# A change to a kernel

A Trainium2 kernel in raw Bass. Each change is traced through the code before it is run; then its result is given, and at the end why.

## The inputs

From the reference program:

~~~python
kernel_name = 'mk_perceiver_d2_seqx_r2_5acb4f'
~~~

The reference program's inputs, by name, type and shape:

~~~text
x: float32 [32, 32, 512]
ctx_1024: float32 [32, 257, 512]
L0_xattn_Wq: float32 [512, 512]
L0_xattn_bq: float32 [512]
L0_xattn_Wk: float32 [512, 512]
L0_xattn_bk: float32 [512]
L0_xattn_Wv: float32 [512, 512]
L0_xattn_bv: float32 [512]
L0_xattn_Wo: float32 [512, 512]
L0_xattn_bo: float32 [512]
L0_attn_Wq: float32 [512, 512]
L0_attn_Wk: float32 [512, 512]
L0_attn_Wv: float32 [512, 512]
L0_attn_gate_w: float32 [512, 512]
L0_attn_gate_b: float32 [512]
L0_attn_p_w: float32 [512, 512]
L0_attn_p_b: float32 [512]
L0_attn_out_w: float32 [512, 512]
L0_attn_out_b: float32 [512]
L0_attn_clock_w: float32 [512, 16]
L0_attn_clock_b: float32 [16]
L0_attn_ln1_g: float32 [512]
L0_attn_ln1_b: float32 [512]
L0_attn_ln2_g: float32 [512]
L0_attn_ln2_b: float32 [512]
L0_attn_mlp_w1: float32 [512, 2048]
L0_attn_mlp_b1: float32 [2048]
L0_attn_mlp_w2: float32 [2048, 512]
L0_attn_mlp_b2: float32 [512]
L0_ffn_Wg: float32 [512, 2048]
L0_ffn_bg: float32 [2048]
L0_ffn_Wu: float32 [512, 2048]
L0_ffn_bu: float32 [2048]
L0_ffn_Wd: float32 [2048, 512]
L0_ffn_bd: float32 [512]
L0_ffn_Wq: float32 [512, 512]
L0_ffn_keys: float32 [4, 64, 2, 64]
L0_ffn_down_embed: float32 [2048, 512]
L0_ffn_up_embed: float32 [2048, 512]
L1_xattn_ln_g: float32 [512]
L1_xattn_ln_b: float32 [512]
L1_xattn_Wq: float32 [512, 1024]
L1_xattn_Wkv: float32 [512, 2048]
L1_xattn_Wm: float32 [512, 1024]
L1_xattn_Wo: float32 [1024, 512]
L1_xattn_bo: float32 [512]
L1_attn_A: float32 [128]
L1_attn_Wb: float32 [512, 128]
L1_attn_bb: float32 [128]
L1_attn_Wc: float32 [128, 512]
L1_attn_bc: float32 [512]
L1_attn_Wd: float32 [512, 512]
L1_attn_bd: float32 [512]
L1_attn_Wdelta: float32 [512, 128]
L1_attn_bdelta: float32 [128]
L1_ffn_fast_b: float32 [16, 16]
L1_ffn_w_fc: float32 [2048, 512]
L1_ffn_w_proj: float32 [512, 2048]
L1_ffn_u: float32 [2048, 16]
L1_ffn_v: float32 [16, 512]
L1_ffn_gate: float32 []
~~~

## The kernel

This version passes the check below. Parts that the changes do not touch are left out, as marked.

~~~python
import numpy as np
import concourse.bass as bass
from concourse import mybir
from contextlib import ExitStack
B, L, D = 32, 32, 512
N = B * L
M = 257
KT_ = D // 128
TT = N // 128
C2 = N // 512
F = 2048
NQ = F // 512
# ... lines 13 to 76 left out
def perceiver(nc, dram, out):
# ... lines 78 to 83 left out
    with ctx:
# ... lines 85 to 104 left out
        with ExitStack() as until_last:
            def shared(name, shape):
                return until_last.enter_context(nc.sbuf_tensor(name, shape, f32))
            Y = shared("Y", [128, 4, N])
            XN = shared("XN", [128, 4, N])
            H = shared("H", [128, 2, 4, N])
# ... lines 111 to 174 left out
        def region(spec, base=R, limit=RN):
            got, at = {}, 0
            for name, shape in spec:
# ... lines 178 to 181 left out
                elif len(shape) == 3:
# ... lines 183 to 188 left out
        act_bank_full, act_bank_free = sem("act_bank_full"), sem("act_bank_free")
        dve_bank_full, dve_bank_free = sem("dve_bank_full"), sem("dve_bank_free")
# ... lines 191 to 206 left out
        S = {n: sem(n) for n in (
            "b_ckln", "b_clock", "b_gsp", "b_gcs", "b_gcp", "b_pdif", "b_pexp", "b_sq", "b_rn", "b_cos",
# ... lines 209 to 224 left out
        turn = [0]
        def plan(name, src, slots=None):
            if slots is None:
                s = turn[0] % 6
                turn[0] += 1
# ... lines 230 to 236 left out
        for n_, w in (("aq", "L0_xattn_Wq"), ("ak", "L0_xattn_Wk"), ("av", "L0_xattn_Wv"), ("ao", "L0_xattn_Wo"),
                      ("bv", "L0_attn_Wv"), ("bq", "L0_attn_Wq"), ("bk", "L0_attn_Wk"), ("bg", "L0_attn_gate_w"),
                      ("bp", "L0_attn_p_w"), ("bo", "L0_attn_out_w")):
            plan(n_, rows4(w))
        pieces, piece_no = [], {}
        def plan_split(name, src):
            plan(name, src, turn[0] % 2)
            turn[0] += 1
# ... lines 245 to 247 left out
        turn[0] = 0
# ... lines 249 to 262 left out
        expert_slots = iter([(turn[0] + i) % 2 for i in range(2)] + [2, 3, 4, 5] + [(turn[0] + i) % 2 for i in range(2)])
# ... lines 264 to 279 left out
        def W(name):
            return arena[:, slot_of[name], :, :]
# ... lines 282 to 285 left out
        xtm, ctm = XN[:, :, :].rearrange("p a b -> p (a b)").rearrange("p (t d) -> p t d", t=8), \
            Y[:, :, :].rearrange("p a b -> p (a b)").rearrange("p (t d) -> p t d", t=8)
        ctxT32 = Y
        VA = H[:, 0].rearrange("p a b -> p (a b)").rearrange("p (t d) -> p t d", t=8)
# ... lines 290 to 294 left out
        RB = region([("v", (8, 16, 33)), ("ot", (4, N)), ("reset", (1, N)), ("ck", (1, N)), ("p", (4, 256)), ("p2", (1, N)),
                     ("out", (8, 128)), ("rg", (1, N)), ("cw", (4, 16)), ("t", (2, N)), ("pm", (1, 32)), ("lg", (1, N))])
        RC = region([("sim", (8, 512)), ("kb", (4, 128)), ("Tx", (8, PH, 32)), ("Ex", (8, PH, 32)), ("Ry", (8, PH, 64)),
                     ("Ey", (8, PH, 64)), ("eq", (1, 2048)), ("s", (4, 512)), ("xv", (1, 8)),
                     ("pj", (2, 512)), ("tv", (8, 8)), ("ti", (8, 8)), ("cand", (PH, 64)), ("rep", (PH, 64)),
                     ("t8", (PH, 8)), ("na", (PH, 8)), ("z", (1, 4)), ("rz", (1, 4)), ("ge", (PH, 8)), ("rs", (PH, 8)),
                     ("sd", (8, 64)), ("sel", (PH, 64))])
        RT = RC
        CWQ = XN[:, 2:4].rearrange("p a b -> p (a b)").rearrange("p (k n) -> p k n", k=4)
        hid_raw = R[:, 16384:16384 + 1024].rearrange("p (i n) -> p i n", i=2)
        SJ = [H[:, 0], H[:, 1], XN]
        R2 = R[:, 10304:14400]
        RD = region([("tail", (8, 128)), ("vtail", (1, 1024)), ("pt", (4, 512))], base=R2, limit=4096)
        RD["vt"] = Y[:, :, :]
        kts = [R[:, 5152 * i:5152 * i + 5152].rearrange("p (o i m) -> p o i m", o=8, i=2) for i in range(2)]
        last_rows = R[:, 9248:10272]
        RDm = region([("m256", (8, 32))], base=R[:, 14400:15592], limit=1192)
        RDa = region([("p", (4, 612)), ("kv", (2, 8, 64))], base=arena[:, 2:4, :, :].rearrange("p s a b -> p (s a b)"), limit=4096)
        XNf = XN[:, :, :].rearrange("p a b -> p (a b)")
        RDx = region([("o", (8, CT)), ("q", (2, 8, 64)), ("ptail", (1, 512)), ("aot", (2, 256))], base=XNf, limit=4096)
        OUT1 = RDx["o"]
        stage_out = [R[:, 5152:5152 + 4096].rearrange("p (b o t) -> p b o t", b=PAIRS, o=4),
# ... lines 317 to 322 stand in the diff
        ct_first = arena[:, 3, :, :].rearrange("p k (b m) -> p k b m", b=2)
        def batch_keys(bb):
            keys = kts[bb // 2 % 2].rearrange("p o i m -> p o (i m)")
            return keys[:, :, 289 * (bb % 2):289 * (bb % 2) + 289]
        def probs(bb, g, a, n):
            at_ = 320 * (bb % 2) + (a + 33 if bb % 2 else a)
            return RDa["p"][:, g, at_:at_ + n]
        tail = RD["tail"].rearrange("p o (i m) -> p o i m", i=2)
        RE = region([("dl", (1, N)), ("bb", (1, N)), ("z", (2, N)), ("t", (2, N)), ("reset", (1, N)), ("hh", (1, N)),
                     ("wc", (1, 512))])
        RE["sh"] = R[:, 13544:13544 + N].rearrange("p (b l) -> p b l", l=L)
        RF = region([("z", (1, N)), ("z2", (1, N)), ("r", (4, 512))])
        vT = R[:, 9216:9280].rearrange("p (k n) -> p k n", k=4)
        u_raw, u_row, proj_row = R[:, 14568:16616], R[:, 16616:17128], R[:, 17128:17640]
        sum_in = [R[:, 14656:15168], arena[:, 2:4, :, :].rearrange("p s a b -> p (s a b)")[:, 3472:3984]]
        SCALE = region([("sums", (2, 16)), ("total", (1, 4)), ("s", (1, 20)), ("rs", (1, 20))], base=scales, limit=80)
        e_delta_b = H[:, 0, 2, :].rearrange("p (k n) -> p k n", k=4)
        e_d = H[:, 0, 0:2, :].rearrange("p a b -> p (a b)").rearrange("p (k n) -> p k n", k=4)
        up_raw = [H[:, 1, 0:2, :].rearrange("p a b -> p (a b)").rearrange("p (k n) -> p k n", k=4),
                  H[:, 1, 2:4, :].rearrange("p a b -> p (a b)").rearrange("p (k n) -> p k n", k=4),
                  R[:, 9448:11496].rearrange("p (k n) -> p k n", k=4), R[:, 11496:13544].rearrange("p (k n) -> p k n", k=4)]
        BLOCKS = [("fp", 0), ("ff", 0), ("ff", 1), ("fp", 1), ("fp", 2), ("ff", 2), ("ff", 3), ("fp", 3)]
# ... lines 345 to 361 left out
        LNS = [dict(src=XT, dst=XN, z=one(rows(RB["ot"])), double=True, plain=True, g="L0_attn_ln1_g", b="L0_attn_ln1_b"),
               dict(src=Y, dst=XN, z=one(R[:, 8320:12416].rearrange("p (t d) -> p t d", t=TT)), double=False, plain=False,
                    g="L0_attn_ln2_g", b="L0_attn_ln2_b"),
               dict(src=XT, dst=Y, z=one(R[:, 4608:8704].rearrange("p (t d) -> p t d", t=TT)), double=False, plain=False, g=None, b=None),
               dict(src=XT, dst=XN, z=halves(rows(Y), R[:, 5152:9248].rearrange("p (t d) -> p t d", t=TT)), double=True, plain=False,
                    g="L1_xattn_ln_g", b="L1_xattn_ln_b"),
               dict(src=XT, dst=Y, z=halves(R[:, 0:4096].rearrange("p (t d) -> p t d", t=TT), rows(XN)), double=False, plain=False, g=None, b=None),
# ... lines 369 to 374 left out
        def ch(c):
            return slice(512 * c, 512 * c + 512)
        def cs(cc):
            return slice(CT * cc, CT * cc + CT)
        def tl(t):
            return slice(128 * t, 128 * t + 128)
        block = ctx.enter_context(nc.Block())
        @block.tensor
        def _(pe):
            stage = [0]
            mm = nc.tensor.matmul
# ... lines 386 to 390 left out
            def open_act(key):
                u = UA.new(key)
                if u >= 4:
                    pe.wait_ge(act_bank_free, u - 3)
                return UA.banks[u % 4]
# ... lines 396 to 400 left out
            def on_act(key):
                pe.wait_ge(act_bank_free, UA.at[key] + 1)
            def on_dve(key):
                pe.wait_ge(dve_bank_free, UV.at[key] + 1)
            def weight(name):
                pe.wait_ge(slot_full[slot_of[name]], 16 * load_no[name])
# ... lines 407 to 410 left out
            def linear(bank, w, cols_, x, xc, more=False):
                for k in range(4):
                    last = mm(bank, w[:, k, cols_], x[:, k, xc], start=(k == 0), stop=(k == 3 and not more))
                return last
            def token_rows(l, c):
                for t in range(4 * c, 4 * c + 4):
                    b = open_dve(("lt", l, t)) if c else open_act(("lt", l, t))
# ... lines 418 to 420 left out
            def features(l, c, key="feat"):
                if c:
                    on_dve(("lt", l, 7))
                else:
                    on_act(("lt", l, 3))
                for k in range(4):
                    b = open_act((key, l, c, k))
# ... lines 428 to 430 left out
            def three(bank, highs, lows, first=True, last=True):
                for k in range(4):
                    for i, (a, b_) in enumerate(((highs[0], highs[1]), (lows[0], highs[1]), (highs[0], lows[1]))):
                        done = mm(bank, a(k), b_(k), start=(first and k == 0 and i == 0), stop=(last and k == 3 and i == 2))
# ... lines 435 to 437 left out
            for t in range(TT):
                b = open_act(("ldk", t))
                for k in range(4):
                    last = mm(b[:, tl(k)], ctm[:, t, tl(k)], tab("dft"), start=True, stop=True)
                last.then_inc(act_bank_full, 1)
            for t in range(TT):
                pe.wait_ge(xn_tile, t + 1)
                b = open_dve(("ldq", t))
                for k in range(4):
                    last = mm(b[:, tl(k)], xtm[:, t, tl(k)], tab("dft"), start=True, stop=True)
                last.then_inc(dve_bank_full, 1)
            pe.wait_ge(S["a_blo"], 1)
            on_act(("ldk", TT - 1))
            for t in range(TT):
                on_dve(("ldq", t))
                for i, (name, high, low) in enumerate((("qf", lq_high, lq_low), ("kf", lk_high, lk_low))):
                    pe.wait_ge(S["a_wlo"], i + 1)
                    b = open_dve((name, t)) if i else open_act((name, t))
                    mm(b[:, :], dc_r[:, :], bias_parts[:, i, :], start=True, stop=False)
# ... lines 457 to 461 left out
            def values_of(t):
                pe.wait_ge(S["a_clo"], t // 4 + 1)
                b = open_act(("av", t))
# ... lines 465 to 470 left out
            mm(b[0:32, 0:32], RA["cx"].rearrange("p a b -> p (a b)"), tab("corr"), start=True, stop=True
# ... lines 472 to 475 left out
            on_act(("av", TT - 1))
            pe.wait_ge(mt_ready, 1)
            for c in range(C2):
                for k in range(4):
                    b = open_act(("agg", c, k))
                    for t in range(4 * c, 4 * c + 4):
                        last = mm(b[:, tl(t % 4)], VA[:, t, tl(k)], RA["mt"][:, t, :], start=True, stop=True)
                    last.then_inc(act_bank_full, 1)
            pe.wait_ge(S["a_wlo"], 4)
            for c in range(C2):
                on_act(("agg", c, 3))
# ... lines 487 to 498 left out
            def project_half(w, o, c):
                b = open_act((w, o, c))
                linear(b[:, :], W(w), tl(o), XN, ch(c)).then_inc(act_bank_full, 1)
            def project(o, names):
                for w in names:
                    for c in range(C2):
                        project_half(w, o, c)
            pe.wait_ge(in_small, 48)
            for c in range(C2):
                if c:
                    features(0, c)
                    weight("bp")
                    project_half("bp", 0, 0)
                normed(pe, 0, c)
                b = open_act(("clock", c))
                for k in range(4):
                    last = mm(b[0:16, :], RB["cw"][:, k, :], XN[:, k, ch(c)], start=(k == 0), stop=(k == 3))
                last.then_inc(act_bank_full, 1)
                weight("bg")
                project_half("bg", 0, c)
            for w in ("bq", "bk"):
                weight(w)
            def clocks(o):
                pe.wait_ge(S["b_clock"], C2)
                for c in range(C2):
                    b = open_dve(("ck", o, c))
                    mm(b[:, :], tab("expand", 16)[:, tl(o)], RB["ck"][0:16, 0, ch(c)], start=True, stop=True
                       ).then_inc(dve_bank_full, 1)
            def rotations(o):
                for i, w in enumerate(("bq", "bk")):
                    for c in range(C2):
                        on_act((w, o, c))
                        b = open_dve(("r" + w, o, c))
                        mm(b[:, :], tab("rot"), H[:, 0, i, ch(c)], start=True, stop=True).then_inc(dve_bank_full, 1)
            def norm_sums(o):
                pe.wait_ge(S["b_sq"], 4 * (o + 1))
                b = open_act(("n", o))
                for s_ in range(4):
                    for i in range(2):
                        for c in range(C2):
                            j = 32 * (2 * i + c)
                            last = mm(b[j:j + 32, 0:128], tab("head_sum")[:, 12 - 4 * s_:44 - 4 * s_], H[:, 0, 2 + i, tl(4 * c + s_)],
                                      start=(s_ == 0), stop=(s_ == 3), tile_position=(0, j), skip_group_check=True)
                last.then_inc(act_bank_full, 1)
            def norm_spread(o):
                pe.wait_ge(S["b_rn"], o + 1)
                for c in range(C2):
                    two = [open_dve(("n", o, i, c)) for i in range(2)]
                    for s_ in range(4):
                        for i in range(2):
                            j = 32 * (2 * i + c)
                            last = mm(two[i][:, tl(s_)], tab("expand")[j:j + 32, tl(s_)], norms[j:j + 32, :], start=True, stop=True,
                                      tile_position=(j, 0))
                            if s_ == 3:
                                last.then_inc(dve_bank_full, 1)
            def gate_unit(o, c):
                b = open_dve(("bg", o, c))
                linear(b[:, :], W("bg"), tl(o), XN, ch(c)).then_inc(dve_bank_full, 1)
            def scores(o):
                heads = [open_act(("s", o, h)) for h in range(4)]
                for i in range(4):
                    for h in range(4):
                        hp = slice(32 * h, 32 * h + 32)
                        mm(heads[h][32 * i:32 * i + 32, 0:256].rearrange("p (x n) -> p x n", x=TT), tab("ident")[hp, hp],
                           tab("causal")[hp, :].unsqueeze(1).to_broadcast([32, TT, 32]), start=True, stop=False,
                           tile_position=(32 * h, 32 * i), skip_group_check=True)
                for tt in range(TT):
                    if tt == 4 and o < 2:
                        gate_unit(o + 2, 0)
                    if tt % 4 == 0:
                        on_dve(("n", o, 1, tt // 4))
                    for i in range(4):
                        tok = slice(128 * tt + 32 * i, 128 * tt + 32 * i + 32)
                        for h in range(4):
                            hp = slice(32 * h, 32 * h + 32)
                            last = mm(heads[h][32 * i:32 * i + 32, 32 * tt:32 * tt + 32], H[hp, 0, 1, tok], H[hp, 0, 0, tok],
# ... lines 575 to 584 stand in the diff
                        tt = 2 * u + t
                        for h in range(4):
                            for i in range(4):
                                r = slice(32 * i, 32 * i + 32)
                                last = mm(b[r, 33 * (4 * t + h):33 * (4 * t + h) + 33], RB["p"][r, h, 32 * tt:32 * tt + 32],
                                          RB["v"][r, tt, 4 * o + h, :], start=True, stop=True, tile_position=(32 * i, 32 * i))
                    last.then_inc(dve_bank_full, 1)
            def turn(o):
                on_dve(("pv", o, 3))
                for hf in range(2):
                    b = open_act(("turn", o, hf))
                    for t in range(4):
# ... lines 597 to 608 stand in the diff
                last.then_inc(act_bank_full, 1)
            free_after_act("bv")
            project(1, ("bg",))
            pe.wait_ge(S["n_plain"], TT)
            for c in range(C2):
                features(0, c, "plain")
            project(1, ("bp",))
            norm_spread(0)
            for o in range(4):
                if o < 3:
                    clocks(o + 1)
                scores(o)
                if o < 2:
                    gate_unit(o + 2, 1)
                if o:
                    turn(o - 1)
                if o < 3:
                    project(o + 1, ("bq", "bk"))
# ... lines 627 to 645 stand in the diff
            features(1, 0)
            on_dve(("bo", 3, 1))
            token_rows(1, 1)
            end_stage(ahead=True)
            def split_linear(b, name, o, high, low, c, new=False):
                n = piece_no[(name, o)]
                pe.wait_ge(S["w_low"], n + 1)
                for k in range(4):
                    if new:
                        pe.wait_ge(S["x_low"], 4 * c + k + 1)
                    wh, wl = piece_high[:, n % PIECES, k, :], piece_low[:, n % PIECES, k, :]
                    for i, (w_, x_) in enumerate(((wh, high), (wh, low), (wl, high))):
                        last = mm(b[:, :], w_, x_[:, k, ch(c)], start=(k == 0 and i == 0), stop=(k == 3 and i == 2))
                return last
            def down(name, j, ready, first, then=None):
                for c in range(C2):
                    pe.wait_ge(ready, first + 8 * j + (4 * c + 4 if (name, j) == ("b2", 0) else 7 + c))
                    for o in range(4):
                        b = open_dve((name, j, c, o))
                        split_linear(b, (name, j), o, hid_high, hid_low, c).then_inc(dve_bank_full, 1)
                        if c == C2 - 1:
# ... lines 667 to 670 left out
            for j in range(NQ):
                for o, c in b1_order(j):
                    b = open_act(("b1", j, o, c))
# ... lines 674 to 684 left out
            for c in range(C2):
                normed(pe, 2, c)
                for o in range(4):
                    if (o, c) == (3, 0):
                        features(2, 1)
                    b = open_act(("cq", o, c))
                    linear(b[:, :], CWQ, tl(o), Y, ch(c)).then_inc(act_bank_full, 1)
            on_act(("cq", 3, C2 - 1))
            pe.wait_ge(S["c_kb"], 16)
            for t in range(TT):
                b = open_act(("sim", t))
                for j in range(4):
                    last = mm(b[:, tl(j)], H[:, 0, j, tl(t)], RC["kb"][:, j, :], start=True, stop=True)
                last.then_inc(act_bank_full, 1)
            pe.wait_ge(S["x_low"], 5 * C2)
            for j in range(NQ):
                for o in range(4):
                    for c in range(C2):
                        b = open_act(("cg", j, o, c))
# ... lines 704 to 712 left out
            def factors_in(n):
                j, t = n // TT, n % TT
                if t == 0:
                    weight(("ce", j))
                b = open_act(("ce", j, t))
                linear(b[:, :], W(("ce", j)), tl(t % 4), Y, ch(t // 4)).then_inc(act_bank_full, 1)
# ... lines 719 to 727 left out
            def factors_out(n):
                j, t = n // TT, n % TT
                if t == 0:
                    weight(("cf", j))
                if n >= STEPS - 4:
                    on_dve(("pt", j, t))
                elif t % 4 == 0:
                    on_dve(("pt", j, t + 3))
                b = open_dve(("cf", j, t))
                if n >= STEPS - 4:
                    for o in range(4):
                        last = linear(b[:, tl(o)], W(("cf", j)), tl(o), SJ[j % 3], tl(t))
                    last.then_inc(dve_bank_full, 1)
                else:
                    linear(b[:, :], W(("cf", j)), tl(t % 4), SJ[j % 3], ch(t // 4)).then_inc(dve_bank_full, 1)
# ... lines 743 to 746 left out
            for n in range(STEPS):
# ... lines 748 to 754 left out
                elif n >= LAG:
# ... lines 756 to 764 left out
            def memory(pr, units):
                pe.wait_ge(S["d_clo"], pr + 1)
                for o in units:
                    b = open_dve(("mem", pr, o)) if o in (2, 3) else open_act(("mem", pr, o))
                    for k in range(4):
                        wh, wl = wmh[:, o // 4, k, tl(o % 4)], wml[:, o // 4, k, tl(o % 4)]
                        for n_, (w_, c_) in enumerate(((wh, cth), (wh, ctl), (wl, cth))):
                            last = mm(b[:, :].rearrange("p (a c) -> p a c", a=2), w_, c_[:, k, :, :],
                                      start=(k == 0 and n_ == 0), stop=(k == 3 and n_ == 2))
                    last.then_inc(dve_bank_full if o in (2, 3) else act_bank_full, 1)
            def last_memory():
                on_act(("mrow", 1))
                b = open_act("m256")
# ... lines 778 to 780 left out
            def projections():
                for g_, (w, half) in enumerate(GROUPS):
                    for c in range(C2):
                        if g_ == 0:
                            pe.wait_ge(S["d_xlo"], c + 1)
                        for o in range(4):
                            n = 4 * g_ + o
                            pe.wait_ge(S["d_plo"], n + 1)
                            b = open_act((w, half, o, c))
                            for k in range(4):
                                wh, wl = dp_high[:, o, k, :], dp_low[:, o, k, :]
                                for i, (w_, x_) in enumerate(((wh, dx_high), (wh, dx_low), (wl, dx_high))):
                                    last = mm(b[:, :], w_, x_[:, k, ch(c)], start=(k == 0 and i == 0), stop=(k == 3 and i == 2))
# ... lines 794 to 796 left out
                            elif n == 1:
# ... lines 798 to 806 left out
            def attention_scores(bb):
                tk = slice(32 * (bb % 2), 32 * (bb % 2) + 32)
                for half in range(2):
                    two = [open_act(("sc", bb, 2 * half + par)) for par in range(2)]
                    for c in range(4):
                        for par in range(2):
                            rows = slice(64 * par, 64 * par + 64)
                            last = mm(two[par][32 * c:32 * c + 32, 0:289], RDx["q"][rows, bb // 2 % 2, 4 * half + c, tk],
# ... lines 815 to 817 left out
            def out_rows(pr):
                on_dve(("pv", 2 * pr + 1))
                b = open_act(("ot", pr))
# ... lines 821 to 824 left out
            def prob_blocks(bb):
                on_act(("sc", bb, 3))
# ... lines 827 to 836 left out
            def weighted(bb):
# ... lines 838 to 840 left out
                def part(lhs, rhs, first, row, stop):
                    for g in range(4):
                        for c in range(4):
                            a = 128 * (4 * (g // 2) + c) + 64 * (g % 2)
                            last = mm(b[32 * c:32 * c + 32, 64 * g:64 * g + 64], lhs[:, 128 * g + 32 * c:128 * g + 32 * c + 32],
# ... lines 846 to 859 left out
            for h in range(2):
                b = open_act(("mrow", h))
                for k in range(4):
                    for i, (c_, w_) in enumerate(((last_high, wmh), (last_low, wmh), (last_high, wml))):
                        last = mm(b[0:32, :], c_[:, k, :], w_[:, h, k, :], start=(k == 0 and i == 0), stop=(k == 3 and i == 2))
# ... lines 865 to 867 left out
            def output(cc):
                for h in range(2):
                    weight(("dw", h))
                for o in range(4):
                    b = open_dve(("dw", cc, o))
                    for k in range(8):
                        last = mm(b[:, 0:CT], W(("dw", k // 4))[:, k % 4, tl(o)], OUT1[:, k, :], start=(k == 0), stop=(k == 7))
                    last.then_inc(dve_bank_full, 1)
            for pr in range(PAIRS):
# ... lines 877 to 881 left out
                on_act(("mem", pr, OT1 - 1))
# ... lines 883 to 897 left out
                if pr and pr % (CB // 2) == 0:
                    on_act(("ot", pr - 1))
# ... lines 900 to 912 left out
            on_act(("ot", PAIRS - 1))
# ... lines 914 to 923 left out
            def scale_row(key, at_):
                pe.wait_ge(S["f_rs"], 1)
                b = open_dve(("rs", key))
                for o in range(4):
                    last = mm(b[:, tl(o)], SCALE["rs"][:, 0, at_ + o:at_ + o + 1].to_broadcast([128, 128]), tab("ident"),
# ... lines 929 to 931 left out
            for c in range(C2):
# ... lines 933 to 935 left out
                b = open_act(("dl", c))
                linear(b[:, :], e_delta_b, slice(0, 128), Y, ch(c)).then_inc(act_bank_full, 1)
# ... lines 938 to 940 left out
            for c in range(C2):
                b = open_dve(("bb", c))
                linear(b[:, :], e_delta_b, slice(128, 256), Y, ch(c)).then_inc(dve_bank_full, 1)
            pe.wait_ge(S["e_wd"], 16)
            pe.wait_ge(in_small, 112)
            def ed_first(o, c):
                b = open_dve(("ed", o, c))
                linear(b[:, :], e_d, tl(o), Y, ch(c), more=True)
                return b
            def ed_then(b, o, c):
                mm(b[:, :], RE["wc"][:, 0, tl(o)], RE["hh"][:, 0, ch(c)], start=False, stop=True).then_inc(dve_bank_full, 1)
# ... lines 952 to 967 left out
            def low_rank_in(c):
                on_act(("feat", 5, c, 3))
                pe.wait_ge(S["f_vlo"], 1)
                b = open_act(("z", c))
                for k in range(4):
                    for i, (v_, y_) in enumerate(((0, Yh), (0, Yl), (1, Yh))):
                        last = mm(b[0:16, :], v_parts[:, v_, k, :], y_[:, k, ch(c)], start=(k == 0 and i == 0), stop=(k == 3 and i == 2))
                last.then_inc(act_bank_full, 1)
            def low_rank_mix(c):
                on_act(("z", c))
                b = open_act(("z2", c))
                mm(b[0:LR, :], FB, RF["z"][0:16, 0, ch(c)], start=True, stop=True).then_inc(act_bank_full, 1)
            low_rank_in(0)
            low_rank_mix(0)
            def f_up_main(j, c, o):
                b = open_act(("ff", j, c, o))
                for k in range(4):
                    for part in (Yh, Yl):
                        mm(b[:, :], block_tern(("ff", j))[:, k, tl(o)], part[:, k, ch(c)], start=(k == 0 and part is Yh), stop=False)
                return b
            def f_up_low_rank(b, j, c, o):
                mm(b[:, :], UT[:, 512 * j + 128 * o:512 * j + 128 * o + 128], Z2[:, ch(c)],
                   start=False, stop=True).then_inc(act_bank_full, 1)
            def f_up(j, c, outs=range(4)):
                pe.wait_ge(S["f_tern"], BLOCKS.index(("ff", j)) + 1)
                for o in outs:
                    b = f_up_main(j, c, o)
                    if j == 0:
                        on_act(("z2", c))
                    f_up_low_rank(b, j, c, o)
            def f_down(j, c):
                pe.wait_ge(S["f_tern"], BLOCKS.index(("fp", j)) + 1)
                pe.wait_ge(S["f_lo"], 8 * j + 4 * c + 4)
                for o in range(4):
                    b = open_dve(("fp", j, c, o))
                    for k in range(4):
                        for part in (Hh, Hl):
                            last = mm(b[:, :], block_tern(("fp", j))[:, k, tl(o)], part[:, k, ch(c)],
# ... lines 1006 to 1027 left out
            def step(ins):
                ins.then_inc(step_sem, 1)
                steps[0] += 1
                eng.wait_ge(step_sem, steps[0])
# ... lines 1032 to 1035 left out
        def _(act):
            end_stage, step = common(act, act_step)
            fn = nc.scalar.activation
            def unit(key):
                u = UA.at[key]
                act.wait_ge(act_bank_full, u + 1)
                return UA.banks[u % 4]
            def copy_out(dst, src):
                fn(dst, src, ACT.Copy).then_inc(act_bank_free, 1)
# ... lines 1045 to 1059 left out
            def features(l, c, dst=None, key="feat"):
                spec = LNS[l]
                for k in range(4):
# ... lines 1063 to 1066 left out
                    else:
                        copy_out(x, b[:, :])
            def split_high(n):
                if n < len(pieces):
# ... lines 1071 to 1074 left out
                    fn(piece_high[:, n % PIECES], W(name)[:, :, tl(o)], ACT.Copy).then_inc(S["w_high"], 1)
            def first_weight_high(i):
                name = ("aq", "ak", "av", "ao")[i]
                act.wait_ge(slot_full[slot_of[name]], 16 * load_no[name])
                fn(first_high_of(i), W(name), ACT.Copy).then_inc(S["a_whi"], 1)
# ... lines 1080 to 1095 left out
            for t in range(TT):
# ... lines 1097 to 1099 left out
                copy_out(RA["qs"][:, t % 2, :], b[:, :])
# ... lines 1101 to 1103 left out
                elif t in (3, 4):
                    first_weight_high(t - 1)
            copy_out(VA[:, 0, :], unit(("av", 0))[:, :])
# ... lines 1107 to 1109 left out
            for t in range(1, TT):
                copy_out(VA[:, t, :], unit(("av", t))[:, :])
# ... lines 1112 to 1116 left out
            deviations(0, 0)
            features(0, 0)
            end_stage()
            def gate_half(o, c):
                fn(gate_buf[o % 2][:, ch(c)], unit(("bg", o, c))[:, :], ACT.Identity, bias=col("L0_attn_gate_b", o)
                   ).then_inc(act_bank_free, 1)
            def power_half(o, c):
                b = unit(("bp", o, c))
                fn(p_buf[o % 2][:, ch(c)], b[:, :], ACT.Identity, bias=col("L0_attn_p_b", o)).then_inc(act_bank_free, 1)
            deviations(0, 1)
            for c in range(C2):
                if c:
                    features(0, c)
                    power_half(0, 0)
                b = unit(("clock", c))
                fn(RB["ck"][0:16, 0, ch(c)], b[0:16, :], ACT.Identity, bias=col("clock_b", 0, 16)).then_inc(act_bank_free, 1)
                gate_half(0, c)
            act.wait_ge(act_bank_free, UA.at[("clock", C2 - 1)] + 1)
            def log1pexp(z, t, done):
                step(fn(t, z, ACT.Abs))
                step(fn(t, t, ACT.Exp, scale=-1.0))
# ... lines 1138 to 1146 stand in the diff
                    vrow(("bg", o, C2 - 1))
                if o:
                    act.wait_ge(S["b_gcs"], o)
                log1pexp(gate_buf[o % 2], RB["lg"][:, 0, :], S["b_gsp"])
            def powers_in(o):
                for c in range(0 if o else 1, C2):
                    power_half(o, c)
            def gates_exp(o):
                act.wait_ge(S["b_gcs"], o + 1)
                fn(gate_buf[o % 2], RB["t"][:, 1, :], ACT.Exp).then_inc(S["b_gcp"], 1)
                act.wait_ge(S["b_pdif"], o + 1)
                fn(p_buf[o % 2], p_buf[o % 2], ACT.Exp).then_inc(S["b_pexp"], 1)
            def queries_keys(o):
                for i, w in enumerate(("bq", "bk")):
                    for c in range(C2):
# ... lines 1162 to 1168 stand in the diff
            gates_in(0)
            powers_in(0)
# ... lines 1171 to 1181 stand in the diff
                    gates_exp(o + 1)
                for h in range(4):
                    b = unit(("s", o, h))
                    fn(RB["p"][:, h, :], b[:, 0:256], ACT.Exp, scale=32 ** -0.5).then_inc(act_bank_free, 1)
                if o:
# ... lines 1187 to 1195 stand in the diff
                fn(xn_high[:, k, ch(c)], XN[:, k, ch(c)], ACT.Copy).then_inc(S["x_high"], 1)
            def inputs(c):
                for k in range(4):
                    b = unit(("feat", 1, c, k))
                    fn(XN[:, k, ch(c)], b[:, :], ACT.Identity, scale=col(LNS[1]["g"], k), bias=col(LNS[1]["b"], k)
                       ).then_inc(act_bank_free, 1)
                    if k:
                        normed_high(c, k - 1)
                normed_high(c, 3)
            warm()
            deviations(1, 0)
            split_high(0)
            split_high(1)
            inputs(0)
            end_stage()
            for n in range(2, 4):
                split_high(n)
            deviations(1, 1)
            for j in range(NQ):
                for i, (o, c) in enumerate(b1_order(j)):
                    n = 8 * j + i
# ... lines 1217 to 1236 left out
            for c in range(C2):
                for o in range(4):
                    if (o, c) == (3, 0):
                        features(2, 1)
                    copy_out(H[:, 0, o, ch(c)], unit(("cq", o, c))[:, :])
            for c in range(C2):
                fn(y_high[:, :, ch(c)], Y[:, :, ch(c)], ACT.Copy).then_inc(S["x_high"], 1)
            for t in range(TT):
                copy_out(RC["sim"][:, t, :], unit(("sim", t))[:, :])
# ... lines 1246 to 1311 left out
            for h in range(2):
                act.wait_ge(slot_full[slot_of[("dm", h)]], 16 * load_no[("dm", h)])
                fn(wmh[:, h], W(("dm", h)), ACT.Copy).then_inc(S["d_whi"], 1)
# ... lines 1315 to 1324 left out
            def memory(pr, units):
                for o in units:
                    if pr == 1:
                        act.wait_ge(spilled[0], 16 * len(GROUPS) // 2)
                    copy_out(kts[pr % 2][:, o, :, 0:256], unit(("mem", pr, o))[:, :].rearrange("p (i m) -> p i m", i=2))
            def d_piece_high(n):
                if n < 4 * len(GROUPS):
# ... lines 1332 to 1335 left out
                    fn(dp_high[:, n % 4], W(name)[:, :, tl(n % 4)], ACT.Copy).then_inc(S["d_phi"], 1)
# ... lines 1337 to 1347 left out
            def out_rows(pr):
                b = unit(("ot", pr))
                at_ = 64 * (pr % (CB // 2))
                copy_out(OUT1[:, :, at_:at_ + 64].rearrange("p o (i q) -> p i o q", i=2),
# ... lines 1352 to 1362 left out
            for h in range(2):
                copy_out(last_rows[0:32, ch(h)], unit(("mrow", h))[0:32, :])
            for g_, (w, half) in enumerate(GROUPS):
                if g_ >= 2:
                    act.wait_ge(spilled[g_ % 2], 16 * (g_ // 2))
                elif g_ == 1:
                    act.wait_ge(S["d_xlo"], C2)
                for c in range(C2):
                    for o in range(4):
                        copy_out(stage_out[g_ % 2][:, 8 * c:8 * c + 8, o, :],
# ... lines 1373 to 1375 left out
                        elif 4 * g_ + o == 1:
                            copy_out(RDm["m256"], unit("m256")[:, 0:256].rearrange("p (o b) -> p o b", o=8))
# ... lines 1378 to 1436 left out
            copy_out(RF["z"][0:16, 0, ch(0)], unit(("z", 0))[0:16, :])
# ... lines 1438 to 1455 left out
            copy_out(RF["z"][0:16, 0, ch(1)], unit(("z", 1))[0:16, :])
# ... lines 1457 to 1470 left out
        def _(dve):
            end_stage, step = common(dve, dve_step)
            v = nc.vector
            def unit(key):
                u = UV.at[key]
                dve.wait_ge(dve_bank_full, u + 1)
                return UV.banks[u % 4]
            def on_act(key):
                dve.wait_ge(act_bank_free, UA.at[key] + 1)
# ... lines 1480 to 1517 left out
            def split_low(n):
                if n < len(pieces):
                    name, o = pieces[n]
                    dve.wait_ge(S["w_high"], n + 1)
                    v.tensor_tensor(piece_low[:, n % PIECES], W(name)[:, :, tl(o)], piece_high[:, n % PIECES].bitcast(f32),
# ... lines 1523 to 1533 left out
            def first_weight_low(i):
                dve.wait_ge(S["a_whi"], i + 1)
                v.tensor_tensor(first_low[:, i], W(("aq", "ak", "av", "ao")[i]), first_high_of(i).bitcast(f32), ALU.subtract
# ... lines 1537 to 1564 left out
            for t in range(TT):
                on_act(("qf", t))
# ... lines 1567 to 1573 left out
                elif t in (3, 4):
# ... lines 1575 to 1614 left out
            reset = RB["reset"]
            v.memset(RB["v"][:, :, :, 32:33], 1.0)
# ... lines 1617 to 1623 left out
            for c in range(C2):
                v.scalar_tensor_tensor(RB["ck"][0:16, 0, ch(c)], RB["ck"][0:16, 0, ch(c)], 0.0, RB["t"][0:16, 0, ch(c)],
                                       ALU.max, ALU.add).then_inc(S["b_clock"], 1)
            pcs, q, k = H[:, 1, 2, :], H[:, 0, 0, :], H[:, 0, 1, :]
            t0, t1 = RB["t"][:, 0, :], RB["t"][:, 1, :]
            byb = dict(l=L)
            rg = RB["rg"][:, 0, :]
            def gates(o):
                g, p = gate_buf[o % 2], p_buf[o % 2]
# ... lines 1633 to 1635 left out
                step(v.scalar_tensor_tensor(t0, g, 0.0, RB["lg"][:, 0, :], ALU.max, ALU.add))
                step(v.tensor_tensor_scan(t1, reset[:, 0, :], t0, 0.0, ALU.mult, ALU.subtract))
                v.tensor_scalar(t1, t1, -60.0, 50.0, ALU.max, ALU.min).then_inc(S["b_gcs"], 1)
                on_act(("bp", o, C2 - 1))
                pv3 = p.rearrange("p (b l) -> p b l", **byb)
                step(v.tensor_reduce(RB["pm"][:, 0, :], pv3, AX.X, ALU.max))
                v.tensor_tensor(pv3, pv3, RB["pm"][:, 0, :].unsqueeze(2).to_broadcast([128, B, L]), ALU.subtract
# ... lines 1643 to 1647 left out
                if 0 < o < 3:
                    for c in range(C2):
                        v.tensor_scalar(gate_buf[(o + 1) % 2][:, ch(c)], unit(("bg", o + 1, c))[:, :], col("L0_attn_gate_b", o + 1), None, ALU.add
# ... lines 1651 to 1662 left out
            def rotate(o):
                cos = tab("cos").unsqueeze(1).to_broadcast([128, B, L])
                for w, t_, x in (("bq", t0, q), ("bk", t1, k)):
# ... lines 1666 to 1670 left out
                    on_act((w, o, C2 - 1))
                    x3 = x.rearrange("p (b l) -> p b l", **byb)
                    v.tensor_tensor(x3, x3, cos, ALU.mult).then_inc(S["b_cos"], 1)
                stored(("rbk", o, C2 - 1))
                dve.wait_ge(S["b_cos"], 2 * (o + 1))
                v.tensor_tensor(q, q, t0, ALU.add)
                step(v.tensor_tensor(k, k, t1, ALU.add))
                v.tensor_tensor(q, q, rg, ALU.mult)
                step(v.tensor_tensor(k, k, p_buf[o % 2], ALU.mult))
            def norm(o):
                on_act(("n", o))
                step(v.tensor_scalar(norms, norms, 1e-12, None, ALU.max))
                v.reciprocal(norms, norms).then_inc(S["b_rn"], 1)
            def spread_norm(o):
                for c in range(C2):
                    for i, x in enumerate((q, k)):
                        b = unit(("n", o, i, c))
                        v.tensor_tensor(x[:, ch(c)], b[:, :], x[:, ch(c)], ALU.mult).then_inc(dve_bank_free, 1)
            def normalise(o):
                for u in range(4):
                    b = unit(("pv", o, u))[:, 0:264].rearrange("p (x n) -> p x n", n=33)
                    den = small[:, 48 + 8 * (u % 2):56 + 8 * (u % 2)]
# ... lines 1693 to 1698 stand in the diff
            spread_norm(0)
            for o in range(4):
                if o < 3:
                    gates(o + 1)
                    rotate(o + 1)
                    norm(o + 1)
# ... lines 1705 to 1710 stand in the diff
                        standardise(1, 0)
# ... lines 1712 to 1718 stand in the diff
                    dve.wait_ge(S["x_high"], 4 * c + k + 1)
                    v.tensor_tensor(xn_low[:, k, ch(c)], XN[:, k, ch(c)], xn_high[:, k, ch(c)].bitcast(f32), ALU.subtract
                                    ).then_inc(S["x_low"], 1)
            split_low(0)
            split_low(1)
            inputs_low(0)
            end_stage()
            statistics(1, 1)
            split_low(2)
            standardise(1, 1)
            split_low(3)
            step(v.tensor_tensor(XT[:, :, 0:512], XT[:, :, 0:512], Y[:, :, 0:512], ALU.add))
            for j in range(NQ):
                for i, (o, c) in enumerate(b1_order(j)):
                    n = 8 * j + i
                    dve.wait_ge(S["h_high"], n + 1)
                    v.tensor_tensor(hid_low[:, o, ch(c)], hid_raw[:, n % 2], hid_high[:, o, ch(c)].bitcast(f32), ALU.subtract
                                    ).then_inc(S["h_low"], 1)
                    if n == 1:
                        inputs_low(1)
                        step(v.tensor_tensor(XT[:, :, 512:1024], XT[:, :, 512:1024], Y[:, :, 512:1024], ALU.add))
# ... lines 1740 to 1746 left out
            for c in range(C2):
                dve.wait_ge(S["x_high"], 4 * C2 + c + 1)
                v.tensor_tensor(y_low[:, :, ch(c)], Y[:, :, ch(c)], y_high[:, :, ch(c)].bitcast(f32), ALU.subtract
# ... lines 1750 to 1752 left out
            def route_keys(t):
                on_act(("sim", t))
# ... lines 1755 to 1838 left out
            def weigh(j, t):
                on_act(("ce", j, 3 if t < 4 else 7))
# ... lines 1841 to 1848 left out
            for j in range(NQ):
                for o in range(4):
                    for c in range(C2):
                        u = 8 * j + 2 * o + c
                        on_act(("cg", j, o, c))
# ... lines 1854 to 1860 left out
                        elif c == 0:
# ... lines 1862 to 1887 left out
            def memory_low(h):
                dve.wait_ge(S["d_whi"], h + 1)
                v.tensor_tensor(wml[:, h], W(("dm", h)), wmh[:, h].bitcast(f32), ALU.subtract).then_inc(S["d_wlo"], 1)
            for n in range(1, STEPS + 1):
# ... lines 1892 to 1898 left out
                elif n > LAG:
# ... lines 1900 to 1915 left out
            def d_piece_low(n):
                if n < 4 * len(GROUPS):
                    dve.wait_ge(S["d_phi"], n + 1)
                    v.tensor_tensor(dp_low[:, n % 4], W(GROUPS[n // 4])[:, :, tl(n % 4)], dp_high[:, n % 4].bitcast(f32),
# ... lines 1920 to 1964 left out
            for pr in range(PAIRS):
# ... lines 1966 to 1983 left out
                elif pr == PAIRS - 1:
                    statistics(4, 0)
                    standardise(4, 0)
                on_act(("sc", b1, 3))
                if pr:
                    dve.wait_ge(act_bank_full, UA.at[("ot", pr - 1)] + 1)
# ... lines 1990 to 2060 left out
            def inputs_low(c):
                if c:
                    on_act(("ff", 0, 0, 2))
# ... lines 2064 to 2091 left out
            for j in range(NQ):
# ... lines 2093 to 2099 left out
                elif j == 1:
# ... lines 2101 to 2105 left out
        def _(pool):
# ... lines 2107 to 2115 left out
            for c in range(C2):
                for k in range(4):
                    g.tensor_tensor(Y[:, k, ch(c)], y_high[:, k, ch(c)].bitcast(f32), y_low[:, k, ch(c)].bitcast(f32), ALU.add
# ... lines 2119 to 2125 left out
            for pr in range(PAIRS):
# ... lines 2127 to 2129 left out
                elif pr >= 2:
# ... lines 2131 to 2147 left out
        def _(sp):
# ... lines 2149 to 2188 left out
            sp.dma_start(RB["cw"], dram["L0_attn_clock_w"].rearrange("(k p) n -> p k n", p=128)).then_inc(in_small, 16)
# ... lines 2190 to 2283 left out
def layouts(inputs):
# ... lines 2285 to 2296 left out
    for name, n in COLUMNS:
# ... lines 2298 to 2300 left out
        elif name == "gate":
# ... lines 2302 to 2340 left out
~~~

## The check

Each version is built for the chip and then run in the instruction-level simulator with its race detector on. The run must end, and the outputs must be finite and agree with the reference within bounds. A version can fail by a data race, a semaphore race, a deadlock, NaN or inf, wrong values, a read of memory that it has not written, or a refusal by the build. The simulator fills memory that was never written with NaN and refuses most reads of bytes that still belong to an earlier tile.

## Change 1, to the kernel above

~~~diff
--- before.py
+++ after.py
@@ -317,6 +317,7 @@
                      XNf.rearrange("p (b o t) -> p b o t", b=PAIRS, o=4)]
         norms = H[:, 0, 2, 0:128]
         gate_buf, p_buf = [H[:, 1, 0, :], H[:, 1, 3, :]], [H[:, 1, 1, :], RB["p2"][:, 0, :]]
+        first_out = [RB["lg"][:, 0, :], gate_buf[0], p_buf[0], H[:, 1, 2, :]]
         EE = [RC["sim"][:, 0:4].rearrange("p t n -> p (t n)"), RC["sim"][:, 4:8].rearrange("p t n -> p (t n)"),
               RC["s"].rearrange("p t n -> p (t n)")]
         ct = H[:, 0, 0:2, :].rearrange("p k (b m) -> p (k b m)", b=2).rearrange("p (k b m) -> p k b m", k=4, b=2)
@@ -575,10 +576,22 @@
                                       start=False, stop=(tt == TT - 1), tile_position=(32 * h, 32 * i), skip_group_check=True)
                             if tt == TT - 1 and i == 3:
                                 last.then_inc(act_bank_full, 1)
+            def first_sums(o, c, groups):
+                if o == 0:
+                    weight("bo")
+                    on_act(("turn", groups - 1, 1))
+                b = open_act(("bo1", o, c))
+                for k in range(groups):
+                    last = mm(b[:, :], W("bo")[:, k, tl(o)], RB["ot"][:, k, ch(c)], start=(k == 0), stop=(k == groups - 1))
+                last.then_inc(act_bank_full, 1)
             def values(o):
                 for u in range(4):
                     if u in (2, 3) and o < 2:
                         project_half("bp", o + 2, u - 2)
+                    elif u in (2, 3) and o == 2:
+                        first_sums(u - 2, 1, 2)
+                    elif u and o == 3:
+                        first_sums(u - 1, 0, 3)
                     on_act(("s", o, 3))
                     b = open_dve(("pv", o, u))
                     for t in range(2):
@@ -597,12 +610,14 @@
                         last = nc.tensor.transpose(b[:, tl(t)], RB["out"][:, 4 * hf + t, :], tab("ident"))
                     last.then_inc(act_bank_full, 1)
             project_half("bp", 0, 1)
+            project(0, ("bq",))
             clocks(0)
-            project(0, ("bq", "bk"))
-            rotations(0)
-            norm_sums(0)
+            project(0, ("bk",))
             weight("bv")
             for t in range(TT):
+                if t == 4:
+                    rotations(0)
+                    norm_sums(0)
                 b = open_act(("v", t))
                 for k in range(4):
                     last = mm(b[:, :], XN[:, k, tl(t)], W("bv")[:, k, :], start=(k == 0), stop=(k == 3))
@@ -627,19 +642,25 @@
                     rotations(o + 1)
                     norm_sums(o + 1)
                 values(o)
+                if o == 2:
+                    first_sums(2, 1, 2)
                 if o < 3:
                     norm_spread(o + 1)
+                if o == 2:
+                    first_sums(3, 1, 2)
+            first_sums(3, 0, 3)
             for w in ("bq", "bk", "bp"):
                 free_after_act(w)
             free_after_dve("bg")
             turn(3)
-            weight("bo")
             on_act(("turn", 3, 1))
             for c in range(C2):
                 for o in range(4):
                     b = open_dve(("bo", o, c))
-                    linear(b[:, :], W("bo"), tl(o), RB["ot"], ch(c)).then_inc(dve_bank_full, 1)
-                    if (o, c) == (1, 1):
+                    for k in range(2 if c else 3, 4):
+                        last = mm(b[:, :], W("bo")[:, k, tl(o)], RB["ot"][:, k, ch(c)], start=(k == (2 if c else 3)), stop=(k == 3))
+                    last.then_inc(dve_bank_full, 1)
+                    if (o, c) == (0, 1):
                         on_dve(("bo", 3, 0))
                         token_rows(1, 0)
             free_after_dve("bo")
@@ -1138,9 +1159,6 @@
                 fn(t, t, ACT.Ln, bias=tab("one")[0:z.shape[0], :]).then_inc(done, 1)
             log1pexp(RB["ck"][0:16, 0, :], RB["t"][0:16, 0, :], S["b_ckln"])
             def gates_in(o):
-                if o == 1:
-                    for c in range(C2):
-                        gate_half(o, c)
                 if o < 2:
                     act.wait_ge(act_bank_free, UA.at[("bg", o, C2 - 1)] + 1)
                 else:
@@ -1162,7 +1180,11 @@
                         b = unit((w, o, c))
                         fn(H[:, 0, 2 + i, ch(c)], b[:, :], ACT.Square).then_inc(S["b_sq"], 1)
                         copy_out(H[:, 0, i, ch(c)], b[:, :])
+            def norm_roots(o):
                 fn(norms, unit(("n", o))[:, 0:128], ACT.Sqrt).then_inc(act_bank_free, 1)
+            def first_sums(o, c):
+                act.wait_ge(S["b_cos"], 7)
+                copy_out(first_out[o][:, ch(c)], unit(("bo1", o, c))[:, :])
             def turned(o):
                 for hf in range(2):
                     copy_out(RB["ot"][:, o, ch(hf)], unit(("turn", o, hf))[:, :])
@@ -1171,11 +1193,15 @@
             gates_exp(0)
             queries_keys(0)
             for t in range(TT):
+                if t == 4:
+                    norm_roots(0)
                 b = unit(("v", t))
                 copy_out(RB["v"][:, t, :, 0:32], b[:, :].rearrange("p (h n) -> p h n", n=32))
-            gates_in(1)
+            for c in range(C2):
+                gate_half(1, c)
             for c in range(C2):
                 features(0, c, Y, "plain")
+            gates_in(1)
             powers_in(1)
             for o in range(4):
                 if o < 3:
@@ -1187,9 +1213,15 @@
                     turned(o - 1)
                 if o < 3:
                     queries_keys(o + 1)
+                    norm_roots(o + 1)
                 if o < 2:
                     gates_in(o + 2)
                     powers_in(o + 2)
+                elif o == 2:
+                    for i in range(4):
+                        first_sums(i, 1)
+            for i in range(4):
+                first_sums(i, 0)
             turned(3)
             def normed_high(c, k):
                 act.wait_ge(act_bank_free, UA.at[("feat", 1, c, k)] + 1)
@@ -1693,6 +1725,11 @@
                     step(v.reciprocal(den, b[:, :, 32]))
                     v.tensor_tensor(RB["out"][:, 2 * u:2 * u + 2, :].rearrange("p t (h n) -> p (t h) n", n=32), b[:, :, 0:32],
                                     den.unsqueeze(2).to_broadcast([128, 8, 32]), ALU.mult).then_inc(dve_bank_free, 1)
+            def first_sums(c):
+                for o in range(4):
+                    on_act(("bo1", o, c))
+                    last = v.tensor_tensor(Y[:, o, ch(c)], first_out[o][:, ch(c)], Y[:, o, ch(c)], ALU.add)
+                step(last)
             gates(0)
             rotate(0)
             norm(0)
@@ -1705,6 +1742,9 @@
                 normalise(o)
                 if o < 3:
                     spread_norm(o + 1)
+                if o == 2:
+                    first_sums(1)
+            first_sums(0)
             for c in range(C2):
                 for o in range(4):
                     if (o, c) == (2, 1):
@@ -1712,7 +1752,7 @@
                     b = unit(("bo", o, c))
                     v.scalar_tensor_tensor(Y[:, o, ch(c)], b[:, :], col("L0_attn_out_b", o), Y[:, o, ch(c)], ALU.add, ALU.add
                                            ).then_inc(dve_bank_free, 1)
-                    if (o, c) == (1, 1):
+                    if (o, c) == (0, 1):
                         statistics(1, 0)
             def inputs_low(c):
                 for k in range(4):
~~~

### Trace

1. Hunks in order.
 - `first_out`: four [128,N] aliases: `RB["lg"]`, `gate_buf[0]` (H[:,1,0]), `p_buf[0]` (H[:,1,1]) and H[:,1,2], which DVE calls `pcs`.
 - PE `first_sums` and its calls in `values`: new ACT-side bank units `("bo1", o, c)`, reading `W("bo")` and `RB["ot"]`.
 - PE prologue: `clocks(0)` goes between bq and bk; `rotations(0)` and `norm_sums(0)` go in front of v4.
 - PE loop tail: more `first_sums`; the final `bo` units sum only the remaining k; `token_rows(1, 0)` moves from (1,1) to (0,1).
 - ACT: `gate_half(1, c)` leaves `gates_in`; `norm_roots` is split from `queries_keys`; `first_sums` waits for `b_cos` 7; the prologue is reordered.
 - DVE: `first_sums(c)` adds `first_out` into Y; `statistics(1, 0)` moves to (0,1).

2. Does ACT consume banks in the order PE opens them? Prologue on PE: bp(0,1), bq(0,0..1), bk(0,0..1), v0..v3, n0, v4..v7, bg(1,0..1), eight plain units, bp(1,0..1). On ACT: `powers_in(0)` takes bp(0,1), `queries_keys(0)` four units, then v0..v3, `norm_roots(0)` at t == 4, v4..v7, `gate_half(1, c)`, eight plain features, `gates_in(1)` (no unit now), `powers_in(1)`. The orders agree unit by unit.

3. The same for the loop. At o=0, PE opens s(0,0..3), bq1, bk1, n1, then bp(2,0), bp(2,1) in `values`. ACT takes the scores, `queries_keys(1)`, `norm_roots(1)`, `powers_in(2)`. At o=2, PE opens s2, turn(1), bq3, bk3, n3, bo1(0,1) at u=2, bo1(1,1) at u=3, then bo1(2,1), and after `norm_spread(3)`, bo1(3,1). ACT: scores, `turned(1)`, `queries_keys(3)`, `norm_roots(3)`, four `first_sums(i, 1)`. At o=3, PE: s3, turn(2), bo1(0..2,0) at u=1,2,3, then bo1(3,0), turn(3). ACT: scores, `turned(2)`, four `first_sums(i, 0)`, `turned(3)`. Both match.

4. Can `clocks(0)` between bq and bk hang? It waits `b_clock` 2, which DVE posts after ACT's `b_ckln`; ACT reaches that `log1pexp` before `gates_in(0)` and before any bq unit. bq(0,1) needs the unit four before it, clock(1), freed, and ACT waits for that same count itself ahead of `log1pexp`. The DVE-side order stays ck0, ck1, then the rotation units. No cycle.

5. Can `rotations(0)` after v3 hang? It needs bk(0,1) copied, which ACT does ahead of v0. `norm_sums(0)` needs `b_sq` 4, posted by `queries_keys(0)`, and the bank of v0, which ACT frees next. DVE's `rotate(0)` merely waits longer. `gates_in(1)` waits `b_gcs` 1, posted in `gates(0)`, ahead of that rotation. It closes.

6. Is `lg` safe under the later `gates_in(1)`? `act.wait_ge(S["b_gcs"], o)` with o=1 follows the stepped DVE read of `lg`. `gate_buf[1]` was filled by `gate_half(1, c)`, and the retained `act_bank_free` wait covers those two writes.

7. Bank hang at o=2? bo1(0,1) needs bq(3,1) freed, bo1(1,1) needs bk(3,0), bo1(2,1) bk(3,1), bo1(3,1) n3; all precede the `b_cos` wait on ACT. s(3,0) then needs bo1(0,1) freed, which needs `b_cos` 7. That comes from DVE's `rotate(3)`, fed by PE's `rotations(3)` before `values(2)`. DVE reaches it before `normalise(2)`, so it does not depend on score 3. DVE's `first_sums(1)` follows `spread_norm(3)`, and PE issues bo1(3,1) right after `norm_spread(3)`. No cycle.

8. Is `b_cos` 7 enough for overwriting `first_out`? DVE posts two per rotate; three rotates make 6, and the seventh is the q product of `rotate(3)`, after all of `gates(3)`.
 - `lg`: last read in `gates(3)`, stepped.
 - `gate_buf[0]` and `p_buf[0]`: used by even o only. The last gates are o=2; `step(v.tensor_tensor(k, k, p_buf[o % 2], ALU.mult))` closes p there. `gate_buf[(o + 1) % 2]` is written for o=1 and 2 only, the latter into buffer 1.
 - `pcs`: its uses lie in left-out lines, apparently in `gates`. The printed remainder of `rotate` after the seventh increment names q, k, t0, t1, rg and `p_buf[1]`, not `pcs`. The Trainium skill's PSUM page says VectorE queues are strict FIFO, but its Vector page warns that program order alone does not make data visible; here there is a semaphore on a later completed instruction. A wait for 7 can be met only by DVE's ordered posts in the printed lines.

9. Are `ot` and `bo` ready? bo1(0,1) waits `weight("bo")` and turn(1,1) with groups=2, so k=0,1 are stored in both halves. bo1(0,0) waits turn(2,1), so k=0..2 are stored. `bo` is the tenth planned weight, slot 3, following `ao`; its load does not depend on bq, bk or bp being freed. The later ot writes by `turned(2)` and `turned(3)` touch k=2 and k=3 only, so they miss k being read.

10. Is each sum complete once? c=1: k=0,1 early, then `range(2, 4)` with start at 2. c=0: k=0..2 early, then `range(3, 4)` with start and stop at 3. Y gains the partial sum, then bank plus bias plus Y. All four k appear once per half.

11. Is Y written before the early add? `features(0, c, Y, "plain")` precedes every bo1 copy on ACT, and `on_act(("bo1", o, c))` counts past those frees. `step(last)` stands before later Y reads. c=0 and c=1 copies use separate columns of `first_out`, so the second set does not overwrite data being read.

12. Is `first_out` overwritten too soon? Likely not: what ACT writes after `deviations(1, 0)` comes behind its statistics on DVE, which follow `first_sums(0)`; the body of `deviations` is left out, but the token rows it handles need bo(3,0) done, also later than `first_sums(0)` and its step.

13. Does moving the statistics to (0,1) hang? PE issues bo(0,1), waits for bo(3,0), transposes rows 0..3 into ACT banks, then bo(1,1). DVE finishes bo(0,1), runs `statistics(1, 0)`, takes bo(1,1), then `standardise(1, 0)` before (2,1). Both sides moved together. Rows of c=0 do not touch the Y columns still being added.

14. Slot frees: `free_after_act` now sits after bo1(3,0), a later point than before; if it counts the latest ACT unit it merely delays reuse. `bo` is freed after its final DVE units, which follow all bo1 matmuls in PE order. Operands are legal: a PSUM bank of 512 fp32, an ACT copy to SBUF, and DVE adds with two SBUF inputs both starting at partition 0.

15. No fault survives. The riskiest access is the copy into `pcs` and `lg` under `act.wait_ge(S["b_cos"], 7)`; the seventh post comes after `gates(3)`, so the line closes it, apart from unprinted uses of `pcs`. The forecast is a pass.

Verdict before the run: it passes the check (chance of passing: 85 in 100).

### Result

The version passed the check. It also gave the right result on a Trainium2 chip.

## Why change 1 passed

A near version failed with a data race:

~~~text
RaceCondition: Single-core race (core 0)
READ(Y) without proper synchronization with prior op WRITE(Y) which is DVE instruction #301, but this READ is only synchronized with DVE instructions through #300.
Prior Instruction I-16905 : DVE TensorTensor wait:S[act_bank_free]>=121 out=[dt.float32@Y_set:[[4096, 128], [1, 512]]] in=[dt.float32@R_set+16608:[[18048, 128], [1, 512]], dt.float32@Y_set:[[4096, 128], [1, 512]]] op=AluOpType.add 
[cut]
~~~

From that version to this one:

~~~diff
--- before.py
+++ after.py
@@ -1729,5 +1729,6 @@
                 for o in range(4):
                     on_act(("bo1", o, c))
-                    v.tensor_tensor(Y[:, o, ch(c)], first_out[o][:, ch(c)], Y[:, o, ch(c)], ALU.add)
+                    last = v.tensor_tensor(Y[:, o, ch(c)], first_out[o][:, ch(c)], Y[:, o, ch(c)], ALU.add)
+                step(last)
             gates(0)
             rotate(0)
~~~

The place most easily broken is the chain of two adds into Y on the same engine. DVE's `first_sums(0)` adds `first_out[o]` into `Y[:, o, ch(c)]`, and the `bo` loop then reads that Y in its `scalar_tensor_tensor`. `unit(("bo", o, c))` waits only for PE's bank, and `on_act(("bo1", o, c))` only for ACT's copy; neither orders DVE's own write before its own read.

`step(last)` closes this: it increments `step_sem` on the fourth add and waits for it. The near version lacked only that. Its message names a DVE TensorTensor add into the start of `Y_set`, 512 columns, which is o=0, c=0. The input `R_set+16608` fits `RB["lg"]`, which is `first_out[0]`. The read is not named; it is likely the `bo(0,0)` add. It was synchronized only through #300, one short of #301.

For c=1 the steps in `normalise(3)` follow the adds, so the exposed call is the c=0 one. The deciding rule comes from the message, and the Trainium skill's VectorE page agrees that the engine's drain does not make a same-engine read after write safe. That page also reports that one intervening DVE op removed the staleness it measured; here three adds intervene, and no chip run of the near version is shown.

The trace in hindsight. The forecast was right. Step 11 decided it: "`step(last)` stands before later Y reads", which is the line the near version lacked. Step 15 ranked the `b_cos` wait as riskiest, a separate access that the passing run also settles in the simulator. Step 8 left the uses of `pcs` to unprinted lines in `gates`, and step 12 rested on the unprinted body of `deviations`; the pass, and the right result on the chip, leave no sign of a fault in either.

To carry over. When a change adds a VectorE write to a buffer that the same engine reads next, look for a semaphore wait that covers that write, or an explicit drain; here the waits for PE's bank and ACT's copy did not order it.
